# A change to a kernel

A Trainium2 kernel in raw Bass. Each change is traced through the code before it is run; then its result is given, and at the end why.

## The inputs

From the reference program:

~~~python
kernel_name = 'mk_vit_tower_d2_tok_img256_r4_a0c09e'
~~~

The reference program's inputs, by name, type and shape:

~~~text
x: float32 [8, 3, 128, 128]
L0_tok_Wp: float32 [768, 64]
L0_tok_bp: float32 [64]
L0_tok_W1: float32 [2, 64]
L0_tok_b1: float32 [64]
L0_tok_W2: float32 [64, 64]
L0_tok_b2: float32 [64]
L0_attn_Wq: float32 [512, 64]
L0_attn_Wk: float32 [64, 64]
L0_attn_Wv: float32 [64, 64]
L0_attn_Wo: float32 [64, 512]
L0_ffn_attention_mask: float32 [8, 1, 1, 1024]
L0_ffn_wr: float32 [64, 1]
L0_ffn_br: float32 [1]
L0_ffn_w1: float32 [64, 256]
L0_ffn_b1: float32 [256]
L0_ffn_w2: float32 [256, 64]
L0_ffn_b2: float32 [64]
L1_attn_edge_index: int32 [2, 16384]
L1_attn_edge_attr: float32 [16384, 3]
L1_attn_Wq: float32 [64, 64]
L1_attn_bq: float32 [64]
L1_attn_Wk: float32 [64, 64]
L1_attn_bk: float32 [64]
L1_attn_Wv: float32 [64, 64]
L1_attn_bv: float32 [64]
L1_attn_Wo: float32 [64, 64]
L1_attn_bo: float32 [64]
L1_attn_We: float32 [3, 8]
L1_attn_be: float32 [8]
L1_ffn_router_w: float32 [8, 64]
L1_ffn_w1: float32 [8, 64, 64]
L1_ffn_b1: float32 [8, 64]
L1_ffn_w2: float32 [8, 64, 64]
L1_ffn_b2: float32 [8, 64]
~~~

## The kernel

This version passes the check below. Parts that the changes do not touch are left out, as marked.

~~~python
import numpy as np
import concourse.bass as bass
from concourse import mybir
from contextlib import ExitStack
P = 128
BATCH, CH, SIDE, PATCH = 8, 3, 128, 16
NP = SIDE // PATCH
TOK = NP * NP
D = 64
HEADS = 8
HD = D // HEADS
EXPERTS = 8
HID = 4 * D
KX = CH * PATCH * PATCH // P
SC0 = 1.0 / float(np.sqrt(np.float32(8)))
SC0_INV = float(np.nextafter(np.float32(1) / np.float32(SC0), np.float32(4)))
FIELDS = {
    "wp": [("Wp", P, KX * D)],
    "pos": [("posW2", D + 2, D), ("posW1", 3, D), ("grid", 3, P)],
    "ident": [("ident", P, P), ("col_idx", P, 1), ("row_pow", P, 2)],
    "attn0": [("Wq0", P, 4 * D), ("Wk0", P, D), ("WoT", P, 4 * D)],
    "both": [("WvT", D, 2 * D), ("w1f", D, HID), ("wr", D, 1), ("Wq1", D, 2 * P), ("Wk1", D, 2 * P), ("Wv1", D, D)],
# ... lines 23 to 30 left out
TWICE = ("both", "expert")
def width(group):
    return sum(n for _, _, n in FIELDS[group])
def vit_tower(nc, I, packs, out):
# ... lines 35 to 38 left out
    ALU = mybir.AluOpType
    ACT = mybir.ActivationFunctionType
    X = mybir.AxisListType.X
    NT = BATCH * TOK
    SLOTS = NT // P
    HALF = NT // 2
    EDGES = I["L1_attn_edge_index"].shape[1]
    ROWE = EDGES // P
    KSEL = max(1, TOK // 2) - 1
    EPS = 1e-5
    WARM = 12
    EXPO = 127
    ABSENT = D * EXPO
    ctx = ExitStack()
    with ctx:
        def sb(name, shape, dt=fp32):
            return ctx.enter_context(nc.sbuf_tensor(name, shape, dt))
        def sem(name):
            return ctx.enter_context(nc.semaphore(name))
        pack = {g: sb(f"pack_{g}", [P, width(g)]) for g in FIELDS}
# ... lines 59 to 64 left out
        Wp = at["Wp"].rearrange("k (q d) -> k q d", d=D)
        posW2, posW1, grid = at["posW2"], at["posW1"], at["grid"]
# ... lines 67 to 69 left out
        WoT = at["WoT"].rearrange("p (q d) -> p q d", d=D)
        w1f, b2f, ones_row, wr, br, b1f = at["w1f"], at["b2f"], at["ones_row"], at["wr"], at["br"], at["b1f"]
        w2f = at["w2f"].rearrange("p (k d) -> p k d", d=D)
        eye2, earlier = at["eye2"], at["earlier"]
# ... lines 74 to 80 left out
        Xt = sb("Xt", [P, 2, KX, HALF])
# ... lines 82 to 87 left out
        mean64 = sb("mean64", [P, P])
        centre = sb("centre", [P, P])
        eps = sb("eps", [P, 1])
        bq_scaled = sb("bq_scaled", [P, 2])
        G = sb("G", [P, HEADS, D])
# ... lines 93 to 104 left out
        wsum = sb("wsum", [P, KX + 1])
        wmean = sb("wmean", [P, KX + 1])
        Wpc = sb("Wpc", [P, KX, D])
        posc = sb("posc", [D + 2, D])
# ... lines 109 to 112 left out
        sq = [sb(f"sq{i}", [P, HALF]) for i in range(4)]
# ... lines 114 to 117 left out
        resT = sb("resT", [P, HALF])
# ... lines 119 to 131 left out
        top0 = sb("top0", [P, 3, SLOTS, HEADS])
        shift = sb("shift", [P, HEADS])
        E0 = sb("E0", [P, SLOTS, HEADS, TOK])
        WoS = sb("WoS", [P, SLOTS, HEADS, D])
# ... lines 136 to 145 left out
        ET = sb("ET", [P, SLOTS, 4, P])
# ... lines 147 to 167 left out
        psum = ctx.enter_context(nc.psum_tensor("psum", [P, 8, 512], fp32))
        B = [psum[:, i, :] for i in range(8)]
        in_ids, in_wp, in_pos, in_ident, in_attn0, in_both, in_mid, in_expert, in_moe = (
            sem(f"in_{n}") for n in ("ids", "wp", "pos", "ident", "attn0", "both", "mid", "expert", "moe"))
        in_x = [sem(f"in_x{i}") for i in range(2)]
        in_wpr = sem("in_wp_rest")
        in_attr, out_done = sem("in_attr"), sem("out_done")
        s_warm, const_edge, const_l1, const_moe = (sem(n) for n in ("warm_ready", "const_edge", "const_l1", "const_moe"))
        s_blk, s_centre = sem("mean64_ready"), sem("centre_ready")
# ... lines 177 to 181 left out
        s_wsum, s_wpc, s_wmean = sem("weight_sums"), sem("weights_centred"), sem("weight_means")
        s_hm, s_hm_ev = sem("token_mean_ps"), sem("token_mean_ready")
        s_h, s_hc, s_sq, s_var, s_lv, s_rs, s_x = (sem("h_ready"), sem("centred_ps"), sem("square_ready"), sem("variance_ps"),
                                                   sem("log_ready"), sem("scale_ready"), sem("x_ready"))
        s_xs = sem("swapped_ready")
        s_q0, s_q0_a, s_q0_v, s_v0, s_v0_ev = (sem("q0_ps"), sem("q0_ready_act"), sem("q0_ready_dve"), sem("v0_ps"),
                                               sem("v0_ready"))
        s_sc0, s_mx0, s_sub0, s_exp0h, s_exp0 = (sem("scores0_ps"), sem("max0_done"), sem("shifted0_ps"), sem("exp0_half_done"),
                                                  sem("exp0_done"))
        s_shift, s_wosa, s_gbar = sem("shift_ready"), sem("wos1_ready_act"), sem("gate_bar_ready")
        s_sum0, s_rinv, s_wos, s_wosd = sem("sum0_done"), sem("rinv_ready"), sem("wos_ready"), sem("wos_ready_dve")
        s_m0, s_m0_ev, s_o0 = sem("mix0_ps"), sem("mix0_ready"), sem("attn0_ps")
        s_wr, s_hid, s_gelu, s_y = sem("weights_ps"), sem("hid_ps"), sem("gelu_ready"), sem("ffn_ps")
        s_cmp, s_rank, s_gate, s_yg, s_res = (sem("ahead_ready"), sem("rank_ps"), sem("gate_ready"), sem("gated_ready"),
                                              sem("residual_ready"))
        s_h2, s_woc, s_boc, s_boc_ev = sem("h2_ready"), sem("wo1_centred"), sem("bias_col_ps"), sem("bias_col_ready")
        s_vec = sem("vector_step")
# ... lines 199 to 210 left out
        out_v = out.rearrange("(c s b) t d -> s (b t) c d", c=2, s=2)
        h4_v = h4[:, :, :].rearrange("p (c s) d -> p s c d", c=2)
        HALVES = (slice(0, P), slice(P, HALF))
        HCS, VS = {1: (7, 4), 2: (0, 4), 3: (6, 1)}, {1: (0, 1), 2: (1, 2), 3: (2, 3)}
        block = ctx.enter_context(nc.Block())
        def bc(ap, axis, n):
            u = ap.unsqueeze(axis)
            shape = list(u.shape)
            shape[axis] = n
            return u.broadcast_to(shape)
        @block.sync
        def _(sp):
            def load(dst, src, s):
                sp.dma_start(dst, src).then_inc(s, 16)
            load(Xt[:, :, 0:4, :], packs["x"][:, :, 0:4, :], in_x[0])
            load(Xt[:, :, 4:6, :], packs["x"][:, :, 4:6, :], in_x[1])
            load(pack["attn0"][:, :], packs["attn0"], in_attn0)
            for c in range(2):
                load(pack["both"][c * D:(c + 1) * D, :], packs["both"][0:D, :], in_both)
            load(pack["mid"][:, :], packs["mid"], in_mid)
            for c in range(2):
                load(pack["expert"][c * D:(c + 1) * D, :], packs["expert"][0:D, :], in_expert)
            load(pack["moe"][:, :], packs["moe"], in_moe)
            sp.wait_ge(s_out_a, 1)
            sp.dma_start(out_v[0], h4_v[:, 0, :, :]).then_inc(out_done, 16)
            sp.wait_ge(out_done, 32)
        @block.gpsimd
        def _(pool):
            gp = nc.gpsimd
            gp.iota(iota16[:, :, :], [[1, 16], [0, P]], base=0, channel_multiplier=0,
                    allow_small_or_imprecise_dtypes=True).then_inc(const_edge, 1)
            gp.memset(mean64[:, :], 0.0).then_inc(s_blk, 1)
            pool.wait_ge(s_blk, 1)
            for c in range(2):
                half = slice(c * D, (c + 1) * D)
                gp.memset(mean64[half, half], 1.0 / D).then_inc(s_blk, 1)
                pool.wait_ge(s_blk, c + 2)
            gp.memset(eps[:, :], EPS).then_inc(s_blk, 1)
            pool.wait_ge(in_ident, 16)
            gp.tensor_copy(row_pow[:, :], row_pow_f).then_inc(const_edge, 1)
            gp.tensor_copy(ident_h[:, :], ident).then_inc(const_moe, 1)
            gp.memset(ones_h[:, :], 1.0).then_inc(const_l1, 1)
            gp.memset(biasP[:, :, :], 0.0).then_inc(const_l1, 1)
            gp.memset(attr[:, :], 1.0).then_inc(const_l1, 1)
            gp.memset(vB[:, :, :, :], 0.0).then_inc(const_l1, 1)
            pool.wait_ge(const_l1, 4)
            for u in range(2):
                gp.memset(vB[u * TOK:(u + 1) * TOK, :, :, u * (HD + 1) + HD:u * (HD + 1) + HD + 1], 1.0).then_inc(const_l1, 1)
                pool.wait_ge(const_l1, 5 + u)
            pool.wait_ge(s_wsum, 3)
            gp.tensor_scalar(wmean[:, 0:KX], wsum[:, 0:KX], 1.0 / D, None, ALU.mult).then_inc(s_wmean, 1)
            gp.tensor_scalar(wmean[0:D + 2, KX:KX + 1], wsum[0:D + 2, KX:KX + 1], 1.0 / D, None, ALU.mult).then_inc(s_wmean, 1)
            def scaled_Wo(s, u, ready):
                pool.wait_ge(s_rinv, ready)
                gp.tensor_tensor(WoS[:, s, 4 * u:4 * u + 4, :].rearrange("p (b n) d -> p b n d", b=2),
                                 bc(WoT[:, 2 * u:2 * u + 2, :], 1, 2),
                                 bc(top0[:, 2, s, 4 * u:4 * u + 4].rearrange("p (b n) -> p b n", b=2), 3, D),
                                 ALU.mult).then_inc(s_wos, 1)
            scaled_Wo(0, 0, 1)
            scaled_Wo(0, 1, 2)
            scaled_Wo(1, 0, 3)
            scaled_Wo(1, 1, 3)
            scaled_Wo(2, 0, 4)
            scaled_Wo(3, 1, 5)
            pool.wait_ge(in_expert, 32)
            gp.memset(rwB[:, :], 0.0).then_inc(s_rwb, 1)
            pool.wait_ge(s_rwb, 1)
            for c in range(2):
                half = slice(c * D, (c + 1) * D)
                gp.tensor_copy(rwB[half, c * EXPERTS:(c + 1) * EXPERTS], rwT[half, :]).then_inc(s_rwb, 1)
            pool.wait_ge(s_rwb, 3)
            pool.wait_ge(s_edge, 1)
            gp.indirect_dma_start(out=attr[:, 0:3], out_offset=None, in_=I["L1_attn_edge_attr"],
                                  in_offset=bass.IndirectOffsetOnAxis(ap=edge_u[:, 0:1], axis=0)).then_inc(in_attr, 16)
            pool.wait_ge(in_mid, 16)
            gp.tensor_scalar(gate_bar[:, :], earlier, -2e-38, None, ALU.mult).then_inc(s_gbar, 1)
            pool.wait_ge(s_h, 2)
            pool.wait_ge(s_x, 3)
            gp.tensor_tensor(resT[:, :], hT[1][:, :], xC[1][:, :], ALU.add).then_inc(s_res, 1)
            pool.wait_ge(in_moe, 16)
            gp.tensor_copy(sel3[:, :, :].rearrange("k q m -> k (q m)"), at["sel3"]).then_inc(const_moe, 1)
            gp.tensor_scalar(bar[:, :, :], earlier8, -2e-38, None, ALU.mult).then_inc(s_bar, 1)
            pool.wait_ge(s_yg, 2)
            pool.wait_ge(s_res, 1)
            gp.tensor_tensor(hT[2][:, :], resT[:, :], yG[:, :], ALU.add).then_inc(s_h2, 1)
            pool.wait_ge(s_hm_ev, 1)
            pool.wait_ge(s_h2, 1)
            gp.tensor_tensor(hM[:, :], hT[2][:, :], meanT[:, :], ALU.add).then_inc(s_h2, 1)
            pool.wait_ge(s_x, 7)
            pool.wait_ge(s_h2, 2)
            gp.tensor_tensor(resT3[:, :], hM[:, :], xC[3][:, :], ALU.add).then_inc(s_res3, 1)
        @block.scalar
        def _(act):
            sc = nc.scalar
            act.dma_start(ids[:, :], I["L1_attn_edge_index"][1, :].rearrange("(p e) -> p e", p=P)).then_inc(in_ids, 16)
            act.dma_start(pack["pos"][0:D + 2, :], packs["pos"][0:D + 2, :]).then_inc(in_pos, 16)
            act.dma_start(pack["wp"][:, 0:2 * D], packs["wp"][:, 0:2 * D]).then_inc(in_wp, 16)
            act.dma_start(pack["wp"][:, 2 * D:], packs["wp"][:, 2 * D:]).then_inc(in_wpr, 16)
            act.dma_start(pack["ident"][:, :], packs["ident"]).then_inc(in_ident, 16)
            sc.preload_act_table_set("natural_log_exp_and_others")
            def deviation(k):
                HC, V, done = B[1], B[2], 0
                act.wait_ge(s_hc, done + 1)
                sc.activation(sq[k][:, :], HC[:, 0:HALF], ACT.Square).then_inc(s_sq, 1)
                if k == 0:
                    sc.activation(hT[0][:, :], HC[:, 0:HALF], ACT.Copy).then_inc(s_h, 1)
                act.wait_ge(s_blk, 4)
                act.wait_ge(s_var, done + 1)
                sc.activation(lv[k][:, :], V[:, 0:HALF], ACT.Ln, bias=eps[:, 0:1]).then_inc(s_lv, 1)
                act.wait_ge(s_lv, done + 1)
                sc.activation(rs[k][:, :], lv[k][:, :], ACT.Exp, scale=-0.5).then_inc(s_rs, 1)
            def deviation_halves(k):
                done = 2 * k - 1
                for h, cols in enumerate(HALVES):
                    act.wait_ge(s_hc, done + h + 1)
                    if k == 3:
                        act.wait_ge(s_boc_ev, 1)
                        sc.activation(sq[k][:, cols], B[HCS[k][h]][:, cols], ACT.Square, bias=bo_col[:, 1:2]).then_inc(s_sq, 1)
                    else:
                        sc.activation(sq[k][:, cols], B[HCS[k][h]][:, cols], ACT.Square).then_inc(s_sq, 1)
                for h, cols in enumerate(HALVES):
                    act.wait_ge(s_var, done + h + 1)
                    sc.activation(lv[k][:, cols], B[VS[k][h]][:, cols], ACT.Ln, bias=eps[:, 0:1]).then_inc(s_lv, 1)
                for h, cols in enumerate(HALVES):
                    act.wait_ge(s_lv, done + h + 1)
                    sc.activation(rs[k][:, cols], lv[k][:, cols], ACT.Exp, scale=-0.5).then_inc(s_rs, 1)
            act.wait_ge(s_posh, 1)
            sc.activation(posh[0:D, :], B[4][0:D, 0:P], ACT.Relu).then_inc(s_posh_ev, 1)
            deviation(0)
            for u in range(2):
                act.wait_ge(s_q0, 2 * u + 1)
                sc.activation(q0[:, 0, 2 * u:2 * u + 2, :], B[4 + u][:, :].rearrange("p (q t) -> p q t", q=2),
                              ACT.Copy).then_inc(s_q0_a, 1)
            act.wait_ge(s_v0, 1)
            sc.activation(v0[:, :, :], psum[:, 2:4, 0:HALF], ACT.Copy).then_inc(s_v0_ev, 1)
            def mixed(s):
                act.wait_ge(s_m0, s + 1)
                sc.activation(M0[:, s, :], B[2 * s][:, 0:D], ACT.Copy).then_inc(s_m0_ev, 1)
            act.wait_ge(s_shift, 1)
            for u in range(2):
                for i in range(4 * u, 4 * u + 4):
                    ins = sc.activation(E0[:, 0, i, :], B[i // 4][:, i % 4 * TOK:(i % 4 + 1) * TOK], ACT.Exp,
                                        bias=shift[:, i:i + 1], scale=SC0)
                ins.then_inc(s_exp0h, 1)
            for s in range(1, SLOTS):
                act.wait_ge(s_sub0, s)
                sc.activation(E0[:, s, :, :].rearrange("p (m q) t -> p m (q t)", m=2), psum[:, 2 * s:2 * s + 2, 0:HALF],
                              ACT.Exp, scale=SC0).then_inc(s_exp0, 1)
            mixed(0)
            act.wait_ge(s_rinv, 4)
            for i in range(4, HEADS):
                ins = sc.activation(WoS[:, 2, i, :], WoT[:, 2 + i % 2, :], ACT.Copy, scale=top0[:, 2, 2, i:i + 1])
            ins.then_inc(s_wosa, 1)
            mixed(1)
            mixed(2)
            mixed(3)
            act.wait_ge(in_mid, 16)
            sc.activation(bq_scaled[:, :], bq1, ACT.Copy, scale=SC0).then_inc(s_bq, 1)
            deviation_halves(1)
            sc.preload_act_table(ACT.Gelu_apprx_tanh)
            for k in range(2):
                act.wait_ge(s_hid, k + 1)
                sc.activation(hid[:, k, :].rearrange("p (c t) -> p c t", c=2), psum[:, 4 * k:4 * k + 2, 0:HALF],
                              ACT.Gelu_apprx_tanh, bias=b1f[:, k:k + 1]).then_inc(s_gelu, 1)
            sc.preload_act_table_set("natural_log_exp_and_others")
            act.wait_ge(s_attrT, 1)
            sc.activation(attrT[:, :], B[7][0:4, 0:TOK], ACT.Copy).then_inc(s_attrT_ev, 1)
            deviation_halves(2)
            act.wait_ge(s_hm, 1)
            sc.activation(meanT[:, :], B[3][:, 0:HALF], ACT.Copy).then_inc(s_hm_ev, 1)
            act.wait_ge(s_bq, 1)
            for c, g, ready in ((0, 0, 1), (1, 0, 4), (1, 1, 4)):
                act.wait_ge(s_q1, ready)
                sc.activation(qT1[:, g, c * HALF:(c + 1) * HALF], B[4 + 2 * c][:, g * HALF:(g + 1) * HALF],
                              ACT.Identity, bias=bq_scaled[:, g:g + 1], scale=SC0).then_inc(s_q1_ev, 1)
            def exp1(s):
                act.wait_ge(s_sub1, s + 1)
                sc.activation(E1[:, s, :, :], E1[:, s, :, :], ACT.Exp).then_inc(s_exp1, 1)
            def et_copy(s):
                act.wait_ge(s_et, s + 1)
                bank = B[2 + s % 2]
                sc.activation(ET[:, s, :, :].rearrange("p q n -> p (q n)"), bank[:, :], ACT.Copy).then_inc(s_et_ev_a, 1)
# ... lines 393 to 423 left out
        def _(dve):
            ve = nc.vector
            step = [0]
            def link(ins):
                step[0] += 1
                ins.then_inc(s_vec, 1)
                dve.wait_ge(s_vec, step[0])
# ... lines 431 to 440 left out
            def hot(k):
                ve.tensor_tensor(onehot[:, 16 * k:16 * k + 16, :], bc(idb[:, k, :], 1, 16), iota16[:, :, :],
                                 ALU.is_equal).then_inc(s_hot, 1)
            def centred(dst, src, sums, n):
                ve.tensor_reduce(sums, src, X, ALU.add).then_inc(s_wsum, 1)
                dve.wait_ge(s_wsum, n)
                ve.scalar_tensor_tensor(dst, bc(sums, len(src.shape) - 1, D), -1.0 / D, src, ALU.mult, ALU.add).then_inc(s_wpc, 1)
            dve.wait_ge(in_pos, 16)
            centred(posc[:, :].unsqueeze(1), posW2.unsqueeze(1), wsum[0:D + 2, KX:KX + 1], 1)
            dve.wait_ge(in_wp, 16)
            centred(Wpc[:, 0:2, :], Wp[:, 0:2, :], wsum[:, 0:2], 2)
            hot(0)
            dve.wait_ge(in_wpr, 16)
            centred(Wpc[:, 2:KX, :], Wp[:, 2:KX, :], wsum[:, 2:KX], 3)
            hot(1)
            hot(2)
            hot(3)
            dve.wait_ge(in_ident, 16)
            dve.wait_ge(s_blk, 3)
            ve.tensor_tensor(centre[:, :], ident, mean64[:, :], ALU.subtract).then_inc(s_centre, 1)
            def normal():
                dve.wait_ge(s_hc, 1)
                dve.wait_ge(s_rs, 1)
                ve.tensor_tensor(xC[0][:, :], B[1][:, 0:HALF], rs[0][:, :], ALU.mult).then_inc(s_x, 1)
            def normal_halves(k):
                for h, cols in enumerate(HALVES):
                    dve.wait_ge(s_hc, 2 * k + h)
                    dve.wait_ge(s_rs, 2 * k + h)
                    ve.tensor_tensor(xC[k][:, cols], B[HCS[k][h]][:, cols], rs[k][:, cols], ALU.mult).then_inc(s_x, 1)
            dve.wait_ge(s_g, 1)
            ve.tensor_copy(G[:, 0:HEADS:2, :], B[6][:, 0:256].rearrange("p (q c) -> p q c", c=D)).then_inc(s_g_ev, 1)
            ve.tensor_copy(G[:, 1:HEADS:2, :], B[5][:, 0:256].rearrange("p (q c) -> p q c", c=D)).then_inc(s_g_ev, 1)
            normal()
            for c in range(2):
                there, here = slice(c * D, (c + 1) * D), slice((1 - c) * D, (2 - c) * D)
                ve.tensor_tensor(xS[there, :], B[1][here, 0:HALF], rs[0][here, :], ALU.mult).then_inc(s_xs, 1)
            dve.wait_ge(s_expo, 4)
            ve.tensor_scalar(expo[:, :, :], B[0][:, 0:2 * TOK].bitcast(i32).rearrange("p (j u) -> p j u", u=2),
# ... lines 479 to 482 left out
            def softmax0_max(s):
                S = psum[:, 2 * s:2 * s + 2, 0:HALF].rearrange("p m (q t) -> p m q t", t=TOK)
                dve.wait_ge(s_sc0, s + 1)
                ve.tensor_reduce(top0[:, 0, s, :].rearrange("p (m q) -> p m q", m=2), S, X, ALU.max,
                                 negate=True).then_inc(s_mx0, 1)
            def softmax0_sum(s, heads, done):
                ve.tensor_reduce(top0[:, 1, s, heads], E0[:, s, heads, :], X, ALU.add).then_inc(s_sum0, 1)
                dve.wait_ge(s_sum0, done)
                ve.reciprocal(top0[:, 2, s, heads], top0[:, 1, s, heads]).then_inc(s_rinv, 1)
            softmax0_max(0)
            dve.wait_ge(s_mx0, 1)
            ve.tensor_scalar(shift[:, :], top0[:, 0, 0, :], SC0, None, ALU.mult).then_inc(s_shift, 1)
            softmax0_max(1)
            softmax0_max(2)
            softmax0_max(3)
            for u in range(2):
                dve.wait_ge(s_exp0h, u + 1)
                softmax0_sum(0, slice(4 * u, 4 * u + 4), u + 1)
            for s in range(1, SLOTS):
                dve.wait_ge(s_exp0, s)
                softmax0_sum(s, slice(0, HEADS), s + 2)
            for s, u in ((3, 0),):
                dve.wait_ge(s_rinv, 5)
                ve.tensor_tensor(WoS[:, s, 4 * u:4 * u + 4, :].rearrange("p (b n) d -> p b n d", b=2),
                                 bc(WoT[:, 2 * u:2 * u + 2, :], 1, 2),
                                 bc(top0[:, 2, s, 4 * u:4 * u + 4].rearrange("p (b n) -> p b n", b=2), 3, D),
                                 ALU.mult).then_inc(s_wosd, 1)
            dve.wait_ge(s_expo_ev, 1)
            link(ve.tensor_scalar(last[:, 0, :], expo[:, :, 1], 0.0, 128.0, ALU.is_gt, ALU.mult))
            link(ve.tensor_tensor(last[:, 1, :], last[:, 0, :], expo[:, :, 1], ALU.add))
            link(ve.tensor_tensor(last[:, 2, :], last[:, 1, :], expo[:, :, 0], ALU.max))
            ve.tensor_scalar(last[:, 0, :], last[:, 2, :], float(D), col_idx, ALU.mult, ALU.add).then_inc(s_key, 1)
            dve.wait_ge(s_h, 1)
            dve.wait_ge(s_o0, 4)
# ... lines 517 to 528 left out
            dve.wait_ge(s_woc, 2)
            ve.scalar_tensor_tensor(Wo1c[:, :], row_sum[:, 0:1].broadcast_to([D, D]), -1.0 / D, Wo1, ALU.mult, ALU.add).then_inc(s_woc, 1)
            ve.scalar_tensor_tensor(bo1c[:, :], row_sum[0:1, 1:2].broadcast_to([1, D]), -1.0 / D, bo_rep[0:1, :], ALU.mult,
                                    ALU.add).then_inc(s_woc, 1)
# ... lines 533 to 537 left out
            W = B[2][:, 0:HALF].rearrange("p (b n) -> p b n", n=TOK)
# ... lines 539 to 575 left out
            def softmax1_shift(s):
                c, j = s // 2, s % 2
                S = psum[:, 4 * c:4 * c + 4, j * P:(j + 1) * P].rearrange("p q (g t) -> p q g t", t=TOK)
                top = top1[:, s, :].rearrange("p (q g) -> p q g", g=2)
                dve.wait_ge(s_sc1, c + 1)
                ve.tensor_reduce(top, S, X, ALU.max).then_inc(s_mx1, 1)
                dve.wait_ge(s_mx1, s + 1)
                ve.tensor_tensor(E1[:, s, :, :].rearrange("p (q g) t -> p q g t", g=2), S, bc(top, 3, TOK),
                                 ALU.subtract).then_inc(s_sub1, 1)
# ... lines 585 to 596 left out
            for c in range(2):
                sl = slice(2 * c, 2 * c + 2)
                C = (B[4], B[5])[c][:, 0:2 * HEADS * (HD + 1)].rearrange("p (s q k) -> p s q k", s=2, k=HD + 1)
# ... lines 600 to 651 left out
        def _(pe):
            mm = nc.tensor.matmul
            rows = [slice(c * D, (c + 1) * D) for c in range(2)]
            def tr(o, i, n):
                return nc.tensor.transpose(o, i, ident[0:n, 0:n])
            def keep_clock(bank, n):
                for _ in range(n):
                    mm(B[bank][:, :], lhsT=warm[:, 0:P], rhs=warm[:, :], start=True, stop=True)
            pe.wait_ge(s_warm, 1)
            keep_clock(1, WARM - 2)
            def embed(q):
                for c in range(2):
                    ins = mm(B[1][rows[c], 0:HALF], lhsT=Wpc[:, q, :], rhs=Xt[:, c, q, :], start=False, stop=(q == KX - 1))
                return ins
            def last_rows(k):
                pe.wait_ge(s_hot, k + 1)
                pe.wait_ge(const_edge, 2)
                for j in range(16 * k, 16 * k + 16):
                    ins = mm(B[0][:, 2 * j:2 * j + 2], lhsT=onehot[:, j, :], rhs=row_pow[:, :], start=True, stop=True)
                ins.then_inc(s_expo, 1)
            def head_products(k):
                for c in range(2):
                    mm(B[6][rows[c], k * D:(k + 1) * D], lhsT=Wq0[0:D, k, :], rhs=Wk0[0:D, :], start=True, stop=True)
                    ins = mm(B[5][rows[c], k * D:(k + 1) * D], lhsT=Wq0[D:P, k, :], rhs=Wk0[D:P, :], start=True, stop=True)
                return ins
            def token_mean(q):
                pe.wait_ge(s_wmean, 1)
                for c in range(2):
                    ins = mm(B[3][rows[c], 0:HALF], lhsT=wmean[:, q:q + 1].broadcast_to([P, D]), rhs=Xt[:, c, q, :],
                             start=False, stop=(q == KX - 1), skip_group_check=True)
                return ins
            pe.wait_ge(in_pos, 16)
            mm(B[4][0:D, 0:P], lhsT=posW1, rhs=grid, start=True, stop=True).then_inc(s_posh, 1)
            keep_clock(3, 1)
            pe.wait_ge(s_wpc, 1)
            pe.wait_ge(s_posh_ev, 1)
            pe.wait_ge(s_warm, 2)
            for c in range(2):
                mm(B[1][rows[c], 0:HALF], lhsT=posc[:, :], rhs=bc(posh[:, :], 1, 2), start=True, stop=False)
            keep_clock(3, 2)
            pe.wait_ge(s_wpc, 2)
            pe.wait_ge(in_x[0], 16)
            embed(0)
            embed(1)
            pe.wait_ge(s_wpc, 3)
            embed(2)
            embed(3)
            last_rows(0)
            pe.wait_ge(in_x[1], 16)
            embed(4)
            embed(5).then_inc(s_hc, 1)
            pe.wait_ge(in_attn0, 16)
            head_products(0)
            head_products(1)
            pe.wait_ge(s_blk, 3)
            pe.wait_ge(s_sq, 1)
            mm(B[2][:, 0:HALF], lhsT=mean64[:, :], rhs=sq[0][:, :], start=True, stop=True).then_inc(s_var, 1)
            head_products(2)
            head_products(3).then_inc(s_g, 1)
            for k in range(1, 4):
                last_rows(k)
            pe.wait_ge(s_x, 1)
            pe.wait_ge(s_g_ev, 2)
            for u in range(2):
# ... lines 716 to 727 left out
            def scores0(s):
                c, j = s // 2, s % 2
                for n in range(2):
# ... lines 731 to 734 left out
                    for b in range(2):
                        tok = slice((2 * j + b) * TOK, (2 * j + b + 1) * TOK)
                        col = (2 * b + n) * TOK
                        for m in range(2):
                            for k in range(2):
                                src = xC[0] if m == c else xS
                                last_mm = s == 0 and n == 1 and b == 1
                                ins = mm(B[2 * s + m][rows[k], col:col + TOK], lhsT=q0[rows[m], c, 2 * n + k, tok],
                                         rhs=src[rows[m], tok], start=(n == 0 and b == 0), stop=last_mm, skip_group_check=True)
                ins.then_inc(s_sc0, 1)
            def shift0(s):
                pe.wait_ge(s_mx0, s + 1)
                for m in range(2):
                    ins = mm(B[2 * s + m][:, 0:HALF], lhsT=ident, rhs=bc(top0[:, 0, s, 4 * m:4 * m + 4], 2, TOK),
                             start=False, stop=True, skip_group_check=True)
                ins.then_inc(s_sub0, 1)
            def mix0(s):
                c, j = s // 2, s % 2
                pe.wait_ge(s_wos, (2, 4, 5, 6)[s])
                if s == 2:
                    pe.wait_ge(s_wosa, 1)
                elif s == 3:
                    pe.wait_ge(s_wosd, 1)
                for q in range(4):
                    for b in range(2):
                        i = 4 * (q // 2) + 2 * b + q % 2
                        ins = mm(B[2 * s][rows[b], 0:D], lhsT=E0[:, s, i, :], rhs=WoS[:, s, i, :],
                                 start=(q == 0), stop=(q == 3))
                ins.then_inc(s_m0, 1)
            def out0(s):
                c, j = s // 2, s % 2
                pe.wait_ge(s_m0_ev, s + 1)
                pe.wait_ge(s_v0_ev, 1)
                pe.wait_ge(s_exp0, 2)
                for b in range(2):
                    tok = slice((2 * j + b) * TOK, (2 * j + b + 1) * TOK)
                    ins = mm(B[1 + 4 * b][rows[c], j * TOK:(j + 1) * TOK], lhsT=M0[rows[b], s, :], rhs=v0[rows[b], c, tok],
                             start=True, stop=True)
                ins.then_inc(s_o0, 1)
# ... lines 774 to 780 left out
            shift0(1)
            shift0(2)
            shift0(3)
            pe.wait_ge(s_exp0h, 2)
            keep_clock(0, 1)
            mix0(0)
            pe.wait_ge(s_exp0, 1)
            pe.wait_ge(s_wmean, 2)
            for c in range(2):
                mm(B[3][rows[c], 0:HALF], lhsT=wmean[0:D + 2, KX:KX + 1].broadcast_to([D + 2, D]), rhs=bc(posh[:, :], 1, 2),
                   start=True, stop=False, skip_group_check=True)
            mix0(1)
            out0(0)
            mix0(2)
            out0(1)
            mix0(3)
            out0(2)
            out0(3)
            pe.wait_ge(s_key, 1)
            tr(B[2][0:TOK, 0:P], last[:, 0, :], P).then_inc(s_keyT, 1)
            token_mean(0)
            pe.wait_ge(s_centre, 1)
            pe.wait_ge(s_h, 2)
            for h, cols in enumerate(HALVES):
                mm(B[HCS[1][h]][:, cols], lhsT=centre[:, :], rhs=hT[1][:, cols], start=True, stop=True).then_inc(s_hc, 1)
            keep_clock(5, 1)
            for h, cols in enumerate(HALVES):
                pe.wait_ge(s_sq, h + 2)
                mm(B[VS[1][h]][:, cols], lhsT=mean64[:, :], rhs=sq[1][:, cols], start=True, stop=True).then_inc(s_var, 1)
            token_mean(1)
            pe.wait_ge(in_mid, 16)
            for c in range(2):
                mm(B[6][rows[c], 0:HALF], lhsT=b2f, rhs=bc(ones_row, 1, 2), start=True, stop=False)
            pe.wait_ge(s_woc, 4)
            for n, row in enumerate((bo_rep[0:1, :], bo1c[:, :])):
                for c in range(2):
                    ins = mm(B[2][rows[c], HALF + n:HALF + n + 1], lhsT=row, rhs=ones_row[:, 0:1], start=True, stop=True)
            ins.then_inc(s_boc, 1)
            token_mean(2)
            pe.wait_ge(s_edge, 1)
            pe.wait_ge(s_boc_ev, 1)
            pe.wait_ge(s_x, 3)
# ... lines 823 to 831 left out
            pe.wait_ge(in_attr, 16)
            pe.wait_ge(const_l1, 3)
            tr(B[7][0:4, 0:TOK], attr[:, :], TOK).then_inc(s_attrT, 1)
            token_mean(3)
            def ffn_out(k):
                pe.wait_ge(s_gelu, k + 1)
                for c in range(2):
                    ins = mm(B[6][rows[c], 0:HALF], lhsT=w2f[:, k, :], rhs=hid[:, k, c * HALF:(c + 1) * HALF], start=False,
                             stop=(k == 1))
                return ins
            ffn_out(0)
            pe.wait_ge(const_l1, 1)
            pe.wait_ge(s_cmp, 1)
            pe.wait_ge(s_gelu, 2)
            for c in range(2):
                ins = mm(B[5][rows[c], 0:HALF], lhsT=ones_h[rows[c], :], rhs=ahead_h[rows[c], :, :].rearrange("p b n -> p (b n)"),
                         start=True, stop=True)
            ins.then_inc(s_rank, 1)
            ffn_out(1).then_inc(s_y, 1)
            pe.wait_ge(s_res, 1)
            for h, cols in enumerate(HALVES):
                mm(B[HCS[2][h]][:, cols], lhsT=centre[:, :], rhs=resT[:, cols], start=True, stop=False)
            pe.wait_ge(s_attrT_ev, 1)
            mm(B[7][0:TOK, D:D + HEADS], lhsT=attrT[:, :], rhs=WeB, start=True, stop=True).then_inc(s_eb, 1)
            for h, cols in enumerate(HALVES):
                pe.wait_ge(s_yg, h + 1)
                mm(B[HCS[2][h]][:, cols], lhsT=centre[:, :], rhs=yG[:, cols], start=False, stop=True).then_inc(s_hc, 1)
            keep_clock(5, 1)
            for h, cols in enumerate(HALVES):
                pe.wait_ge(s_sq, h + 4)
                mm(B[VS[2][h]][:, cols], lhsT=mean64[:, :], rhs=sq[2][:, cols], start=True, stop=True).then_inc(s_var, 1)
            pe.wait_ge(s_biasP, 1)
            for g in range(2):
                ins = mm(B[7][:, g * TOK:(g + 1) * TOK], lhsT=biasP[:, g, :], rhs=ident[0:TOK, 0:TOK],
                         start=True, stop=True)
            ins.then_inc(s_kb, 1)
            token_mean(4)
            token_mean(5).then_inc(s_hm, 1)
            pe.wait_ge(s_x, 5)
            pe.wait_ge(s_kb_ev, 1)
            for W, first, done in ((WkP, 5, s_k1), (WqP, 4, s_q1)):
                for g in range(2):
                    for c in range(2):
# ... lines 875 to 877 left out
                        mm(B[bank][:, at:at + HALF], lhsT=W[rows[c], g, :], rhs=xC[2][rows[c], :],
                           start=True, stop=True).then_inc(done, 1)
            def scores1(c):
                pe.wait_ge(s_q1_ev, 2 * c + 1)
# ... lines 882 to 893 left out
            def values1(c):
                pe.wait_ge(s_sub1, 2)
                for b in range(4):
                    for u in range(2):
                        ins = mm(B[c][rows[u], b * D:(b + 1) * D], lhsT=xC[2][rows[c], b * TOK:(b + 1) * TOK],
                                 rhs=Wv1[rows[c], :], start=True, stop=True)
                ins.then_inc(s_v1, 1)
            def probsT(s):
                pe.wait_ge(s_exp1, s + 1)
                bank = B[2 + s % 2]
                for q in range(4):
                    ins = tr(bank[:, q * P:(q + 1) * P], E1[:, s, 2 * q:2 * q + 2, :], P)
                ins.then_inc(s_et, 1)
# ... lines 907 to 974 left out
            Y = (B[0], B[1])
# ... lines 976 to 1015 left out
_OUTS = [((8, 64, 64), 'float32')]
def kernel(**inputs):
# ... lines 1018 to 1022 left out
    I = {name: _np.asarray(value) for name, value in inputs.items()}
    f4 = _np.float32
    def blocks(a, axis):
        a = _np.moveaxis(a, axis, -1)
        o = _np.zeros(a.shape[:-1] + (2, 4, 32), f4)
        o[..., :HD] = a.reshape(a.shape[:-1] + (2, 4, HD))
        return o.reshape(a.shape[:-1] + (2, P))
    n = _np.arange(NP, dtype=f4) / f4(NP - 1)
    t = _np.arange(P) % TOK
    grid = _np.stack([_np.tile(_np.repeat(n, NP), 2), _np.tile(_np.tile(n, NP), 2), _np.ones(P, f4)])
# ... lines 1033 to 1042 left out
    sel3[_np.arange(3 * EXPERTS), _np.tile(e8, 3)] = 1
# ... lines 1044 to 1086 left out
        for name, rows, cols in parts:
# ... lines 1088 to 1093 left out
    packs = {}
    for name in list(arrays):
        a = arrays.pop(name)
        arrays[f"in_{name}_dram"] = a
        packs[name] = nc.dram_tensor(f"in_{name}_dram", a.shape, _mybir.dt.from_np(a.dtype), kind="ExternalInput").ap()
    args = {}
    for name in ("L1_attn_edge_index", "L1_attn_edge_attr"):
        a = _np.ascontiguousarray(I[name])
        arrays[f"in_{name}_dram"] = a
        args[name] = nc.dram_tensor(f"in_{name}_dram", a.shape, _mybir.dt.from_np(a.dtype), kind="ExternalInput").ap()
    outs = []
    for i, (shape, dtype) in enumerate(_OUTS):
        dt = _mybir.dt.from_np(_np.dtype(dtype))
        outs.append(nc.dram_tensor(f"out_{i}_dram", shape, dt, kind="ExternalOutput").ap())
# ... lines 1108 to 1111 left out
~~~

## The check

Each version is built for the chip and then run in the instruction-level simulator with its race detector on. The run must end, and the outputs must be finite and agree with the reference within bounds. A version can fail by a data race, a semaphore race, a deadlock, NaN or inf, wrong values, a read of memory that it has not written, or a refusal by the build. The simulator fills memory that was never written with NaN and refuses most reads of bytes that still belong to an earlier tile.

## Change 1, to the kernel above

~~~diff
--- before.py
+++ after.py
@@ -169,8 +169,7 @@
         B = [psum[:, i, :] for i in range(8)]
         in_ids, in_wp, in_pos, in_ident, in_attn0, in_both, in_mid, in_expert, in_moe = (
             sem(f"in_{n}") for n in ("ids", "wp", "pos", "ident", "attn0", "both", "mid", "expert", "moe"))
-        in_x = [sem(f"in_x{i}") for i in range(2)]
-        in_wpr = sem("in_wp_rest")
+        in_x = [sem(f"in_x{i}") for i in range(3)]
         in_attr, out_done = sem("in_attr"), sem("out_done")
         s_warm, const_edge, const_l1, const_moe = (sem(n) for n in ("warm_ready", "const_edge", "const_l1", "const_moe"))
         s_blk, s_centre = sem("mean64_ready"), sem("centre_ready")
@@ -186,8 +185,7 @@
         s_xs = sem("swapped_ready")
         s_q0, s_q0_a, s_q0_v, s_v0, s_v0_ev = (sem("q0_ps"), sem("q0_ready_act"), sem("q0_ready_dve"), sem("v0_ps"),
                                                sem("v0_ready"))
-        s_sc0, s_mx0, s_sub0, s_exp0h, s_exp0 = (sem("scores0_ps"), sem("max0_done"), sem("shifted0_ps"), sem("exp0_half_done"),
-                                                  sem("exp0_done"))
+        s_sc0, s_mx0, s_sub0, s_exp0 = sem("scores0_ps"), sem("max0_done"), sem("shifted0_ps"), sem("exp0_done")
         s_shift, s_wosa, s_gbar = sem("shift_ready"), sem("wos1_ready_act"), sem("gate_bar_ready")
         s_sum0, s_rinv, s_wos, s_wosd = sem("sum0_done"), sem("rinv_ready"), sem("wos_ready"), sem("wos_ready_dve")
         s_m0, s_m0_ev, s_o0 = sem("mix0_ps"), sem("mix0_ready"), sem("attn0_ps")
@@ -211,7 +209,7 @@
         out_v = out.rearrange("(c s b) t d -> s (b t) c d", c=2, s=2)
         h4_v = h4[:, :, :].rearrange("p (c s) d -> p s c d", c=2)
         HALVES = (slice(0, P), slice(P, HALF))
-        HCS, VS = {1: (7, 4), 2: (0, 4), 3: (6, 1)}, {1: (0, 1), 2: (1, 2), 3: (2, 3)}
+        HCS, VS = {1: (7, 4), 2: (0, 1), 3: (6, 1)}, {1: (1, 2), 2: (2, 4), 3: (2, 3)}
         block = ctx.enter_context(nc.Block())
         def bc(ap, axis, n):
             u = ap.unsqueeze(axis)
@@ -222,8 +220,9 @@
         def _(sp):
             def load(dst, src, s):
                 sp.dma_start(dst, src).then_inc(s, 16)
-            load(Xt[:, :, 0:4, :], packs["x"][:, :, 0:4, :], in_x[0])
-            load(Xt[:, :, 4:6, :], packs["x"][:, :, 4:6, :], in_x[1])
+            load(pack["wp"][:, :], packs["wp"], in_wp)
+            for i in range(3):
+                load(Xt[:, :, 2 * i:2 * i + 2, :], packs["x"][:, :, 2 * i:2 * i + 2, :], in_x[i])
             load(pack["attn0"][:, :], packs["attn0"], in_attn0)
             for c in range(2):
                 load(pack["both"][c * D:(c + 1) * D, :], packs["both"][0:D, :], in_both)
@@ -257,21 +256,20 @@
             for u in range(2):
                 gp.memset(vB[u * TOK:(u + 1) * TOK, :, :, u * (HD + 1) + HD:u * (HD + 1) + HD + 1], 1.0).then_inc(const_l1, 1)
                 pool.wait_ge(const_l1, 5 + u)
-            pool.wait_ge(s_wsum, 3)
+            pool.wait_ge(s_wsum, 2)
             gp.tensor_scalar(wmean[:, 0:KX], wsum[:, 0:KX], 1.0 / D, None, ALU.mult).then_inc(s_wmean, 1)
             gp.tensor_scalar(wmean[0:D + 2, KX:KX + 1], wsum[0:D + 2, KX:KX + 1], 1.0 / D, None, ALU.mult).then_inc(s_wmean, 1)
-            def scaled_Wo(s, u, ready):
-                pool.wait_ge(s_rinv, ready)
-                gp.tensor_tensor(WoS[:, s, 4 * u:4 * u + 4, :].rearrange("p (b n) d -> p b n d", b=2),
-                                 bc(WoT[:, 2 * u:2 * u + 2, :], 1, 2),
-                                 bc(top0[:, 2, s, 4 * u:4 * u + 4].rearrange("p (b n) -> p b n", b=2), 3, D),
-                                 ALU.mult).then_inc(s_wos, 1)
-            scaled_Wo(0, 0, 1)
-            scaled_Wo(0, 1, 2)
-            scaled_Wo(1, 0, 3)
-            scaled_Wo(1, 1, 3)
-            scaled_Wo(2, 0, 4)
-            scaled_Wo(3, 1, 5)
+            def scaled_Wo(s):
+                pool.wait_ge(s_rinv, s + 1)
+                for u in ((0, 1), (0,), (0,), (1,))[s]:
+                    gp.tensor_tensor(WoS[:, s, 4 * u:4 * u + 4, :].rearrange("p (b n) d -> p b n d", b=2),
+                                     bc(WoT[:, 2 * u:2 * u + 2, :], 1, 2),
+                                     bc(top0[:, 2, s, 4 * u:4 * u + 4].rearrange("p (b n) -> p b n", b=2), 3, D),
+                                     ALU.mult).then_inc(s_wos, 1)
+            scaled_Wo(0)
+            scaled_Wo(1)
+            scaled_Wo(2)
+            scaled_Wo(3)
             pool.wait_ge(in_expert, 32)
             gp.memset(rwB[:, :], 0.0).then_inc(s_rwb, 1)
             pool.wait_ge(s_rwb, 1)
@@ -304,8 +302,6 @@
             sc = nc.scalar
             act.dma_start(ids[:, :], I["L1_attn_edge_index"][1, :].rearrange("(p e) -> p e", p=P)).then_inc(in_ids, 16)
             act.dma_start(pack["pos"][0:D + 2, :], packs["pos"][0:D + 2, :]).then_inc(in_pos, 16)
-            act.dma_start(pack["wp"][:, 0:2 * D], packs["wp"][:, 0:2 * D]).then_inc(in_wp, 16)
-            act.dma_start(pack["wp"][:, 2 * D:], packs["wp"][:, 2 * D:]).then_inc(in_wpr, 16)
             act.dma_start(pack["ident"][:, :], packs["ident"]).then_inc(in_ident, 16)
             sc.preload_act_table_set("natural_log_exp_and_others")
             def deviation(k):
@@ -347,20 +343,19 @@
                 act.wait_ge(s_m0, s + 1)
                 sc.activation(M0[:, s, :], B[2 * s][:, 0:D], ACT.Copy).then_inc(s_m0_ev, 1)
             act.wait_ge(s_shift, 1)
-            for u in range(2):
-                for i in range(4 * u, 4 * u + 4):
-                    ins = sc.activation(E0[:, 0, i, :], B[i // 4][:, i % 4 * TOK:(i % 4 + 1) * TOK], ACT.Exp,
-                                        bias=shift[:, i:i + 1], scale=SC0)
-                ins.then_inc(s_exp0h, 1)
+            for i in range(HEADS):
+                ins = sc.activation(E0[:, 0, i, :], B[i // 4][:, i % 4 * TOK:(i % 4 + 1) * TOK], ACT.Exp,
+                                    bias=shift[:, i:i + 1], scale=SC0)
+            ins.then_inc(s_exp0, 1)
             for s in range(1, SLOTS):
                 act.wait_ge(s_sub0, s)
                 sc.activation(E0[:, s, :, :].rearrange("p (m q) t -> p m (q t)", m=2), psum[:, 2 * s:2 * s + 2, 0:HALF],
                               ACT.Exp, scale=SC0).then_inc(s_exp0, 1)
+            act.wait_ge(s_rinv, 2)
+            for i in range(4, HEADS):
+                ins = sc.activation(WoS[:, 1, i, :], WoT[:, 2 + i % 2, :], ACT.Copy, scale=top0[:, 2, 1, i:i + 1])
+            ins.then_inc(s_wosa, 1)
             mixed(0)
-            act.wait_ge(s_rinv, 4)
-            for i in range(4, HEADS):
-                ins = sc.activation(WoS[:, 2, i, :], WoT[:, 2 + i % 2, :], ACT.Copy, scale=top0[:, 2, 2, i:i + 1])
-            ins.then_inc(s_wosa, 1)
             mixed(1)
             mixed(2)
             mixed(3)
@@ -445,13 +440,11 @@
                 ve.tensor_reduce(sums, src, X, ALU.add).then_inc(s_wsum, 1)
                 dve.wait_ge(s_wsum, n)
                 ve.scalar_tensor_tensor(dst, bc(sums, len(src.shape) - 1, D), -1.0 / D, src, ALU.mult, ALU.add).then_inc(s_wpc, 1)
+            dve.wait_ge(in_wp, 16)
+            centred(Wpc[:, :, :], Wp[:, :, :], wsum[:, 0:KX], 1)
             dve.wait_ge(in_pos, 16)
-            centred(posc[:, :].unsqueeze(1), posW2.unsqueeze(1), wsum[0:D + 2, KX:KX + 1], 1)
-            dve.wait_ge(in_wp, 16)
-            centred(Wpc[:, 0:2, :], Wp[:, 0:2, :], wsum[:, 0:2], 2)
+            centred(posc[:, :].unsqueeze(1), posW2.unsqueeze(1), wsum[0:D + 2, KX:KX + 1], 2)
             hot(0)
-            dve.wait_ge(in_wpr, 16)
-            centred(Wpc[:, 2:KX, :], Wp[:, 2:KX, :], wsum[:, 2:KX], 3)
             hot(1)
             hot(2)
             hot(3)
@@ -485,24 +478,22 @@
                 dve.wait_ge(s_sc0, s + 1)
                 ve.tensor_reduce(top0[:, 0, s, :].rearrange("p (m q) -> p m q", m=2), S, X, ALU.max,
                                  negate=True).then_inc(s_mx0, 1)
-            def softmax0_sum(s, heads, done):
-                ve.tensor_reduce(top0[:, 1, s, heads], E0[:, s, heads, :], X, ALU.add).then_inc(s_sum0, 1)
-                dve.wait_ge(s_sum0, done)
-                ve.reciprocal(top0[:, 2, s, heads], top0[:, 1, s, heads]).then_inc(s_rinv, 1)
+            def softmax0_sum(s):
+                dve.wait_ge(s_exp0, s + 1)
+                ve.tensor_reduce(top0[:, 1, s, :], E0[:, s, :, :], X, ALU.add).then_inc(s_sum0, 1)
+                dve.wait_ge(s_sum0, s + 1)
+                ve.reciprocal(top0[:, 2, s, :], top0[:, 1, s, :]).then_inc(s_rinv, 1)
             softmax0_max(0)
             dve.wait_ge(s_mx0, 1)
             ve.tensor_scalar(shift[:, :], top0[:, 0, 0, :], SC0, None, ALU.mult).then_inc(s_shift, 1)
             softmax0_max(1)
             softmax0_max(2)
             softmax0_max(3)
-            for u in range(2):
-                dve.wait_ge(s_exp0h, u + 1)
-                softmax0_sum(0, slice(4 * u, 4 * u + 4), u + 1)
+            softmax0_sum(0)
             for s in range(1, SLOTS):
-                dve.wait_ge(s_exp0, s)
-                softmax0_sum(s, slice(0, HEADS), s + 2)
-            for s, u in ((3, 0),):
-                dve.wait_ge(s_rinv, 5)
+                softmax0_sum(s)
+            for s, u in ((2, 1), (3, 0)):
+                dve.wait_ge(s_rinv, s + 1)
                 ve.tensor_tensor(WoS[:, s, 4 * u:4 * u + 4, :].rearrange("p (b n) d -> p b n d", b=2),
                                  bc(WoT[:, 2 * u:2 * u + 2, :], 1, 2),
                                  bc(top0[:, 2, s, 4 * u:4 * u + 4].rearrange("p (b n) -> p b n", b=2), 3, D),
@@ -683,33 +674,31 @@
             pe.wait_ge(in_pos, 16)
             mm(B[4][0:D, 0:P], lhsT=posW1, rhs=grid, start=True, stop=True).then_inc(s_posh, 1)
             keep_clock(3, 1)
-            pe.wait_ge(s_wpc, 1)
+            pe.wait_ge(s_wpc, 2)
             pe.wait_ge(s_posh_ev, 1)
             pe.wait_ge(s_warm, 2)
             for c in range(2):
                 mm(B[1][rows[c], 0:HALF], lhsT=posc[:, :], rhs=bc(posh[:, :], 1, 2), start=True, stop=False)
-            keep_clock(3, 2)
-            pe.wait_ge(s_wpc, 2)
             pe.wait_ge(in_x[0], 16)
             embed(0)
             embed(1)
-            pe.wait_ge(s_wpc, 3)
+            pe.wait_ge(in_x[1], 16)
             embed(2)
             embed(3)
             last_rows(0)
-            pe.wait_ge(in_x[1], 16)
+            pe.wait_ge(in_x[2], 16)
             embed(4)
             embed(5).then_inc(s_hc, 1)
-            pe.wait_ge(in_attn0, 16)
-            head_products(0)
-            head_products(1)
+            last_rows(1)
             pe.wait_ge(s_blk, 3)
             pe.wait_ge(s_sq, 1)
             mm(B[2][:, 0:HALF], lhsT=mean64[:, :], rhs=sq[0][:, :], start=True, stop=True).then_inc(s_var, 1)
-            head_products(2)
+            pe.wait_ge(in_attn0, 16)
+            for k in range(3):
+                head_products(k)
             head_products(3).then_inc(s_g, 1)
-            for k in range(1, 4):
-                last_rows(k)
+            last_rows(2)
+            last_rows(3)
             pe.wait_ge(s_x, 1)
             pe.wait_ge(s_g_ev, 2)
             for u in range(2):
@@ -750,11 +739,12 @@
                 ins.then_inc(s_sub0, 1)
             def mix0(s):
                 c, j = s // 2, s % 2
-                pe.wait_ge(s_wos, (2, 4, 5, 6)[s])
-                if s == 2:
+                pe.wait_ge(s_exp0, s + 1)
+                pe.wait_ge(s_wos, s + 2)
+                if s == 1:
                     pe.wait_ge(s_wosa, 1)
-                elif s == 3:
-                    pe.wait_ge(s_wosd, 1)
+                elif s >= 2:
+                    pe.wait_ge(s_wosd, s - 1)
                 for q in range(4):
                     for b in range(2):
                         i = 4 * (q // 2) + 2 * b + q % 2
@@ -765,7 +755,7 @@
                 c, j = s // 2, s % 2
                 pe.wait_ge(s_m0_ev, s + 1)
                 pe.wait_ge(s_v0_ev, 1)
-                pe.wait_ge(s_exp0, 2)
+                pe.wait_ge(s_exp0, 3)
                 for b in range(2):
                     tok = slice((2 * j + b) * TOK, (2 * j + b + 1) * TOK)
                     ins = mm(B[1 + 4 * b][rows[c], j * TOK:(j + 1) * TOK], lhsT=M0[rows[b], s, :], rhs=v0[rows[b], c, tok],
@@ -781,14 +771,13 @@
             shift0(1)
             shift0(2)
             shift0(3)
-            pe.wait_ge(s_exp0h, 2)
-            keep_clock(0, 1)
-            mix0(0)
-            pe.wait_ge(s_exp0, 1)
+            pe.wait_ge(s_exp0, 2)
             pe.wait_ge(s_wmean, 2)
             for c in range(2):
                 mm(B[3][rows[c], 0:HALF], lhsT=wmean[0:D + 2, KX:KX + 1].broadcast_to([D + 2, D]), rhs=bc(posh[:, :], 1, 2),
                    start=True, stop=False, skip_group_check=True)
+            mix0(0)
+            keep_clock(2, 1)
             mix0(1)
             out0(0)
             mix0(2)
@@ -798,7 +787,7 @@
             out0(3)
             pe.wait_ge(s_key, 1)
             tr(B[2][0:TOK, 0:P], last[:, 0, :], P).then_inc(s_keyT, 1)
-            token_mean(0)
+            keep_clock(4, 2)
             pe.wait_ge(s_centre, 1)
             pe.wait_ge(s_h, 2)
             for h, cols in enumerate(HALVES):
@@ -807,7 +796,6 @@
             for h, cols in enumerate(HALVES):
                 pe.wait_ge(s_sq, h + 2)
                 mm(B[VS[1][h]][:, cols], lhsT=mean64[:, :], rhs=sq[1][:, cols], start=True, stop=True).then_inc(s_var, 1)
-            token_mean(1)
             pe.wait_ge(in_mid, 16)
             for c in range(2):
                 mm(B[6][rows[c], 0:HALF], lhsT=b2f, rhs=bc(ones_row, 1, 2), start=True, stop=False)
@@ -816,7 +804,8 @@
                 for c in range(2):
                     ins = mm(B[2][rows[c], HALF + n:HALF + n + 1], lhsT=row, rhs=ones_row[:, 0:1], start=True, stop=True)
             ins.then_inc(s_boc, 1)
-            token_mean(2)
+            token_mean(0)
+            token_mean(1)
             pe.wait_ge(s_edge, 1)
             pe.wait_ge(s_boc_ev, 1)
             pe.wait_ge(s_x, 3)
@@ -832,14 +821,17 @@
             pe.wait_ge(in_attr, 16)
             pe.wait_ge(const_l1, 3)
             tr(B[7][0:4, 0:TOK], attr[:, :], TOK).then_inc(s_attrT, 1)
-            token_mean(3)
             def ffn_out(k):
                 pe.wait_ge(s_gelu, k + 1)
                 for c in range(2):
                     ins = mm(B[6][rows[c], 0:HALF], lhsT=w2f[:, k, :], rhs=hid[:, k, c * HALF:(c + 1) * HALF], start=False,
                              stop=(k == 1))
                 return ins
+            token_mean(2)
             ffn_out(0)
+            pe.wait_ge(s_res, 1)
+            for h, cols in enumerate(HALVES):
+                mm(B[HCS[2][h]][:, cols], lhsT=centre[:, :], rhs=resT[:, cols], start=True, stop=False)
             pe.wait_ge(const_l1, 1)
             pe.wait_ge(s_cmp, 1)
             pe.wait_ge(s_gelu, 2)
@@ -848,23 +840,20 @@
                          start=True, stop=True)
             ins.then_inc(s_rank, 1)
             ffn_out(1).then_inc(s_y, 1)
-            pe.wait_ge(s_res, 1)
-            for h, cols in enumerate(HALVES):
-                mm(B[HCS[2][h]][:, cols], lhsT=centre[:, :], rhs=resT[:, cols], start=True, stop=False)
             pe.wait_ge(s_attrT_ev, 1)
             mm(B[7][0:TOK, D:D + HEADS], lhsT=attrT[:, :], rhs=WeB, start=True, stop=True).then_inc(s_eb, 1)
             for h, cols in enumerate(HALVES):
                 pe.wait_ge(s_yg, h + 1)
                 mm(B[HCS[2][h]][:, cols], lhsT=centre[:, :], rhs=yG[:, cols], start=False, stop=True).then_inc(s_hc, 1)
-            keep_clock(5, 1)
-            for h, cols in enumerate(HALVES):
-                pe.wait_ge(s_sq, h + 4)
-                mm(B[VS[2][h]][:, cols], lhsT=mean64[:, :], rhs=sq[2][:, cols], start=True, stop=True).then_inc(s_var, 1)
             pe.wait_ge(s_biasP, 1)
             for g in range(2):
                 ins = mm(B[7][:, g * TOK:(g + 1) * TOK], lhsT=biasP[:, g, :], rhs=ident[0:TOK, 0:TOK],
                          start=True, stop=True)
             ins.then_inc(s_kb, 1)
+            for h, cols in enumerate(HALVES):
+                pe.wait_ge(s_sq, h + 4)
+                mm(B[VS[2][h]][:, cols], lhsT=mean64[:, :], rhs=sq[2][:, cols], start=True, stop=True).then_inc(s_var, 1)
+            token_mean(3)
             token_mean(4)
             token_mean(5).then_inc(s_hm, 1)
             pe.wait_ge(s_x, 5)
~~~

### Trace

**Step 1, the hunks.**
- `in_x` gets three semaphores, and `in_wpr` and `s_exp0h` go.
- `HCS[2]` becomes (0, 1). `VS[1]` becomes (1, 2) and `VS[2]` becomes (2, 4).
- SP loads all of `pack["wp"]`, then three pieces of `Xt`. ACT loses its two `wp` DMAs.
- Pool waits `s_wsum` 2, and `scaled_Wo` is regrouped (`WoS`, `s_wos`).
- ACT signals slot 0 on `s_exp0`, and scales `WoS[:, 1, 4:8]` before `mixed(0)`.
- DVE centres `Wpc` whole, then `posc`. Softmax sums go slot by slot, and DVE scales (2, 1) and (3, 0).
- PE changes its embed waits and the order of `head_products`, `last_rows`, the `mix0` waits, `keep_clock`, `token_mean`, the resT products and `s_kb`.

**Step 2, input loads.** Do the embeds read landed data? `in_x[i]` covers chunks 2i and 2i+1. `embed(0)` and `embed(1)` follow `in_x[0]`, 2 and 3 follow `in_x[1]`, and 4 and 5 follow `in_x[2]`. Each has its own semaphore and reaches the full 16, which the Trainium skill's DMA page gives as the sign that all data landed. DVE waits `in_wp` 16 for one DMA, so that count is exact.

**Step 3, centring counts.** `s_wsum` and `s_wpc` are 1 after `Wpc` and 2 after `posc`. Pool's wait for 2 covers both `wmean` inputs. PE's `pe.wait_ge(s_wpc, 2)` precedes the posc product and every embed. `hot(0)` to `hot(3)` still run in order, so `last_rows(1)` before the variance only waits on independent DVE work. This closes.

**Step 4, slot counts.** `s_exp0` now runs 1, 2, 3, 4 for slots 0 to 3.
- `softmax0_sum(s)` waits s+1, and `s_rinv` becomes s+1 after slot s.
- `scaled_Wo` raises `s_wos` to 2, 3, 4, 5, and `mix0(s)` waits s+2.
- Slot 1's upper half comes from ACT after `s_rinv` 2, with `s_wosa` 1. Slot 2's upper half and slot 3's lower half come from DVE, with `s_wosd` 1 and 2, matching `s - 1`.
- All eight heads of each slot have one writer.
- ACT's wait for `s_rinv` 2 needs only exponentials already issued, so no cycle forms.
- `out0` waits 3, which is slot 2, the same event as before.

**Step 5, early banks.** B[3] takes the bias mean after `s_exp0` 2, when ACT has read slot 1's banks 2 and 3. `keep_clock(2, 1)` stands behind the same wait. `keep_clock(4, 2)` comes after `out0(2)` waited `s_m0_ev` 3, so ACT has finished B[4]. No later printed `start=True` in B[3] separates the `token_mean` calls. These banks are free.

**Step 6, the second normalisation.** Are B[0] and B[1] free when the resT products move up? `ffn_out(0)` has waited `s_gelu` 1, so Gelu has read hidden banks 0 and 1. `s_res` needs Pool's sum behind `s_h` 2 and `s_x` 3, neither of which needs the later rank product. Between `start=True, stop=False` and the yG products, the printed writes go to B[5], B[6] and B[7], so the groups survive.

VS[2] uses B[2] after both `s_yg` waits, and B[4] after `s_gelu` 2. The next B[4] write follows `s_x` 5, hence `s_rs` 5 and the Ln reads. This closes too.

**Step 7, `s_biasP`.** Now PE waits for it before the `sq[2]` variance. A cycle would need DVE to make `biasP` after `normal_halves(2)`. Those DVE lines are left out, so this stays unresolved.

**Step 8, the first-half variance, `VS[1] = (1, 2)`.** For h = 1 PE writes `B[2][:, 128:256]` after `s_sq` 3 and raises `s_var` to 3. ACT reads it:
`sc.activation(lv[k][:, cols], B[VS[k][h]][:, cols], ACT.Ln, ...)`, and raises `s_lv` to 3.

What does PE do next in B[2]? After `in_mid`, two b2f products into B[6] and `pe.wait_ge(s_woc, 4)`, it runs
`mm(B[2][rows[c], HALF + n:HALF + n + 1], lhsT=row, ...)`, columns 256 and 257. Bytes differ, but bank and quadrants are the same. The Trainium skill's PSUM page says a TensorE write and a ScalarE read of one bank and quadrant collide even at disjoint columns.

Does a wait order them? `in_mid` is a DMA. `s_woc` 4 comes from DVE's `Wo1c` and `bo1c`, made from weights alone. It would carry the Ln read if DVE had already waited on `s_rs` 3, or on another ACT increment at or after that read, earlier in its stream, in left-out lines. The printed PE wait that does carry it, `pe.wait_ge(s_x, 3)`, comes after the bias columns. Before the change the Ln read B[1], so this pair did not exist.

**Step 9, the key transpose in the same bank.** `tr(B[2][0:TOK, 0:P], ...)` raises `s_keyT`, and its consumer's lines are left out. PE's printed evidence of that read being over is `pe.wait_ge(s_edge, 1)`, which also comes after the new h = 1 write. The waits before that write are `s_centre`, `s_h` 2 and `s_sq` 3. DVE waits `s_o0` 4 just before the unseen lines that follow, so whether `s_h` 2 follows the key read cannot be shown. This is a second possible conflict, resting on the same bank move.

**Step 10, weighing.** The counts, weights and regrouped softmax hold. The bank move to B[2] puts an ACT read beside PE's bias-column write with no printed order, and perhaps a key read beside the variance write. Left-out DVE lines could order the first pair, so it is not certain. The possible `s_biasP` cycle ranks below. The forecast is a PSUM bank conflict in B[2] around the first halved variance.

Verdict before the run: it fails with a data race (chance of passing: 44 in 100).

### Result

The version failed with a data race.

~~~text
PsumBankConflict: PSUM bank conflict (core 0): PE WRITE(psum) and the earlier DVE READ(psum) both use PSUM bank 2, partitions 0-31, and nothing orders them: the earlier instruction is DVE instruction #48 and engine PE is only synchronized with DVE instructions through #47.
Prior Instruction I-361 : DVE TensorReduce wait:S[keyT_ps]>=1 out=[dt.float32@edge_set:[[4, 64], [1, 1]]] in=[dt.float32@psum_set+1024:[[4096, 64], [1, 128]]] op=AluOpType.max axis=AxisListType.X  update:S[vector_step]++1
Current Instruction I-814 :  PE Matmult wait:S[square_ready]>=3 out=[dt.float32@psum_set+1152:[[4096, 128], [1, 128]]] in=[dt.float32@sq1_set+128:[[256, 128], [1, 128]], dt.float32@mean64_set:[[128, 128], [1, 128]]] start_tensor_calc=True stop_tensor_calc=True tile_size=(128, 128) tile_position=(0, 0)  update:S[variance_ps]++1
~~~

## Trying a fix

Step 9 found this fault: I-361 is the key read of B[2], DVE #48, while PE's waits before I-814 (`sq1`, column 128) reach only #47. The repair must take `VS[1]` off bank 2. Bank 0 for the first half and bank 1 for the second also remove step 8's pair.

~~~diff
--- before.py
+++ after.py
@@ -210,5 +210,5 @@
         h4_v = h4[:, :, :].rearrange("p (c s) d -> p s c d", c=2)
         HALVES = (slice(0, P), slice(P, HALF))
-        HCS, VS = {1: (7, 4), 2: (0, 1), 3: (6, 1)}, {1: (1, 2), 2: (2, 4), 3: (2, 3)}
+        HCS, VS = {1: (7, 4), 2: (0, 1), 3: (6, 1)}, {1: (0, 1), 2: (2, 4), 3: (2, 3)}
         block = ctx.enter_context(nc.Block())
         def bc(ap, axis, n):
~~~

Bank 0 was last read by `mixed(0)`, covered by `s_m0_ev`, and bank 1 was released with `s_h` 2. PE waits `s_x` 3 before the lines that follow the bias columns, so the Ln reads should be over before banks 0 and 1 are reused. `HCS[2]` and `VS[2]` keep their new banks. The remaining risks are step 7's `s_biasP` cycle and a left-out reader of bank 1, 2 or 4; both seem less likely than a pass. Chance of passing: 80 in 100.

The patched version passed the check.

The run confirms that with `VS[1]` at (0, 1) no fault is left that the check reports; it was not run on a chip. This cures the fault and gives up only that bank pair. "The repair must take `VS[1]` off bank 2" is too strong: for the reported pair a wait covering the reduce would also do. "PE waits `s_x` 3 before the lines that follow the bias columns": `token_mean(0)` and `token_mean(1)`, in B[3], precede it. That `s_h` 2 frees bank 1 rests on left-out lines.

## Why change 1 failed

The rule comes from the message: two engines on one bank and the same partitions must be ordered. The PSUM page states it per bank and 32-partition quadrant, disjoint columns included.

Before the change h = 1 wrote bank 1, so no variance product stood beside the key read.

On a chip, an overlap raises PSUM_COLLISION and mostly corrupts the colliding read; whether the two overlap in time there was not run.

The trace in hindsight. Step 10 ranked step 9's pair second, as "perhaps a key read beside the variance write", behind step 8's bias-column pair, though both follow from the same bank move. The result confirms step 9's doubt, which rested on left-out DVE lines.

Step 7's `s_biasP` order stands unchanged in the patched version, which passed, so it makes no deadlock there. Step 8's pair is not in the patched version, since h = 1 goes back to bank 1; whether left-out DVE waits ordered it in the failing version is not settled.

To carry over. When a change moves a PSUM result to another bank, list the other engines' earlier reads and writes of that bank in the partition quadrants it touches, disjoint columns included, and find for each what orders it before the first write there; a wait that comes after the write does not help. Do the same for the reads of the moved result and the next writes to the bank.
